# A change to a kernel

A Trainium2 kernel in raw Bass. Each change is traced through the code before it is run; then its result is given, and at the end why.

## The inputs

From the reference program:

~~~python
kernel_name = 'mk_gps_d1_gnn_r8_82fce6'
~~~

The reference program's inputs, by name, type and shape:

~~~text
x: float32 [6250, 256]
src: int32 [106250]
dst: int32 [106250]
edge_attr_16: float32 [106250, 16]
L0_gnn_W1: float32 [256, 256]
L0_gnn_att_src1: float32 [8, 32]
L0_gnn_att_dst1: float32 [8, 32]
L0_gnn_W_e1: float32 [16, 256]
L0_gnn_att_e1: float32 [8, 32]
L0_gnn_b1: float32 [256]
L0_gnn_W2: float32 [256, 256]
L0_gnn_att_src2: float32 [8, 32]
L0_gnn_att_dst2: float32 [8, 32]
L0_gnn_W_e2: float32 [16, 256]
L0_gnn_att_e2: float32 [8, 32]
L0_gnn_b2: float32 [256]
L0_mix_W_qkv: float32 [256, 768]
L0_mix_b_qkv: float32 [768]
L0_mix_W_out: float32 [256, 256]
L0_mix_b_out: float32 [256]
L0_ffn_router_w1: float32 [256, 128]
L0_ffn_router_b1: float32 [128]
L0_ffn_router_w2: float32 [128, 6]
L0_ffn_router_b2: float32 [6]
L0_ffn_expert_w1: float32 [6, 256, 256]
L0_ffn_expert_b1: float32 [6, 256]
L0_ffn_expert_w2: float32 [6, 256, 256]
L0_ffn_expert_b2: float32 [6, 256]
L0_ffn_expert_w3: float32 [6, 256, 256]
L0_ffn_expert_b3: float32 [6, 256]
~~~

## The kernel

This version passes the check below. Parts that the changes do not touch are left out, as marked.

~~~python
from contextlib import ExitStack
import numpy as np
import concourse.bass as bass
from concourse import mybir
F32 = mybir.dt.float32
BF16 = mybir.dt.bfloat16
I32 = mybir.dt.int32
U32 = mybir.dt.uint32
ALU = mybir.AluOpType
ACT = mybir.ActivationFunctionType
AX = mybir.AxisListType
P = 128
N = 6250
E = 106250
F = 256
H = 8
# ... lines 17 to 21 left out
GT = P // H
NG = -(-E // (P * GT))
T = NG * GT
EP = T * P
ROW = F + 2 * H
L = 2 * T
NFIX = -(-T // P)
# ... lines 29 to 33 left out
CH = 2 * P
# ... lines 35 to 39 left out
def clear_semaphores(nc, sems):
# ... lines 41 to 46 left out
def build(nc, x, src_t, dst_t, dst_g, first_row, last_row, edge_b, W1, as1, ad1, We1, ae1, b1, W2, as2, ad2, We2,
          ae2, b2, Wqkv, bqkv, Wout, bout, rw1, rb1, rw2, rb2, ew1, eb1, ew2, eb2, ew3, eb3, out):
    with ExitStack() as top:
        def sb(name, shape, dt=F32, ctx=top):
            return ctx.enter_context(nc.sbuf_tensor(name, shape, dt))
        def pb(name, shape, ctx):
            return ctx.enter_context(nc.psum_tensor(name, shape, F32))
        def sem(name, ctx):
# ... lines 55 to 60 stand in the diff
        same = sb("same", [P, NG, P + 1], BF16)
        ends = sb("ends", [P, NG, 2, 2])
        begins = sb("begins", [P, L + 1], BF16)
        ends_sep = sb("ends_sep", [P, L + 1], BF16)
        ends_same = sb("ends_same", [P, L + 1], BF16)
        parts = sb("parts", [P, T, 2, 2])
        src_sb = sb("src_sb", [P, T + GT], I32)
        rel = sb("rel", [P, T])
# ... lines 69 to 74 stand in the diff
        wedge = sb("wedge", [P, 2, H, H])
        gbias = sb("gbias", [P, 2, 2])
        wq = sb("wq", [P, 2, F])
        bq = sb("bq", [P, F])
        vw = sb("vw", [P, 2, F])
# ... lines 80 to 82 left out
        prepare(nc, sb, pb, sem, locals())
        blocks(nc, sb, pb, sem, locals())
        for layer in range(2):
            edges(nc, sb, pb, sem, locals())
            join(nc, sb, pb, sem, locals())
        node = nc.dram_tensor("node", (NP, MW), F32).ap()
        mid = nc.dram_tensor("mid", (NP, MW), F32).ap()
# ... lines 90 to 95 left out
        front(nc, sb, pb, sem, locals())
        dispatch(nc, sb, pb, sem, locals())
        experts(nc, sb, pb, sem, locals())
def prepare(nc, sb, pb, sem, v):
    ident, sep, same = v["ident"], v["sep"], v["same"]
    begins, ends_sep, ends_same, fix_rows = v["begins"], v["ends_sep"], v["ends_same"], v["fix_rows"]
    src_sb, rel, islast, first_sb = v["src_sb"], v["rel"], v["islast"], v["first_sb"]
    row_iota, hsel = v["row_iota"], v["hsel"]
    wext, wedge, gbias = v["wext"], v["wedge"], v["gbias"]
    wq, bq, vw, bvw, cst = v["wq"], v["bq"], v["vw"], v["bvw"], v["cst"]
    with ExitStack() as ctx:
        def tmp(name, shape, dt=F32):
            return sb(name, shape, dt, ctx)
        dst_sb = tmp("dst_sb", [P, T], I32)
        first_b = tmp("first_b", [P, T], I32)
        last_b = tmp("last_b", [P, T], I32)
        dg = tmp("dg", [P, NG, P], I32)
        pcol = tmp("pcol", [P, 1], I32)
# ... lines 114 to 123 left out
        means = tmp("means", [P, 4])
        wv = tmp("wv", [P, 2, F])
        wvT = tmp("wvT", [P, 2, F])
        wo = tmp("wo", [P, 2, F])
        bv = tmp("bv", [P, 2])
# ... lines 129 to 134 stand in the diff
        s_in = sem("prep_in", ctx)
        s_iota = sem("prep_iota", ctx)
        s_same = sem("prep_same", ctx)
        s_sep = sem("prep_sep", ctx)
        s_ready = sem("prep_ready", ctx)
# ... lines 140 to 146 stand in the diff
            loads.append((to, of))
        load(dst_sb[:], v["dst_t"])
        load(src_sb[:, 0:T], v["src_t"])
        load(first_b[:], v["first_row"].broadcast_to((P, T)))
        load(last_b[:], v["last_row"].broadcast_to((P, T)))
        load(first_sb[:], v["first_row"])
        for b in range(NFIX):
            n = min(P, T - b * P)
            load(fix_rows[0:n, b:b + 1], v["first_row"][:, b * P:b * P + n].rearrange("a p -> p a"))
        for k in range(GT):
            load(dg[H * k:H * k + H], v["dst_g"][:, k, :].unsqueeze(0).broadcast_to((H, NG, P)))
        for l in range(2):
            W, a_s, a_d, W_e, a_e = ((v[f"{n}{l + 1}"]) for n in ("W", "as", "ad", "We", "ae"))
            load(wext[:, :, l, 0:F], W.rearrange("(a p) f -> p a f", p=P))
            for j, a in enumerate((a_s, a_d, a_e)):
                load(att[:, 3 * l + j, :], a.rearrange("(a h) c -> a (h c)", a=1).broadcast_to((P, F)))
# ... lines 163 to 168 left out
        load(bq[:], bqkv[:, 0:F].broadcast_to((P, F)))
        load(wv[:], Wqkv[:, 2 * F:3 * F].rearrange("(a p) f -> p a f", p=P))
        load(wo[:], v["Wout"].rearrange("(a p) f -> p a f", p=P))
        load(bo[:], v["bout"].rearrange("(a f) -> a f", a=1).broadcast_to((P, F)))
        for a in range(2):
            load(bv[:, a:a + 1], v["bqkv"].rearrange("(a p b) -> a p b", p=P, b=1)[4 + a])
        @block.sync
        def _(sp):
            for to, of in loads[0::2]:
                sp.dma_start(to, of).then_inc(s_in, 16)
        @block.scalar
# ... lines 180 to 185 stand in the diff
            nc.gpsimd.iota(irow[:], pattern=[[1, P]], base=0, channel_multiplier=0).then_inc(s_iota, 1)
            nc.gpsimd.iota(ihead[:].rearrange("p a (h c) -> p a h c", c=C), pattern=[[4, 2], [1, 4], [0, C]],
                           base=0, channel_multiplier=0).then_inc(s_iota, 1)
            nc.gpsimd.memset(cst[:, 0:1], -0.5)
            nc.gpsimd.memset(cst[:, 1:2], 0.5)
            nc.gpsimd.memset(cst[:, 2:4], 0.0)
            nc.gpsimd.memset(ones[:], 1.0).then_inc(s_iota, 1)
            pool.wait_ge(s_same, 1)
            nc.gpsimd.tensor_scalar(sep[:], same[:], BIG, -BIG, ALU.mult, ALU.add).then_inc(s_sep, 1)
        @block.vector
        def _(vec):
            vec.wait_ge(s_iota, 4)
            nc.vector.tensor_single_scalar(bits[:, 0:1], pcol[:], 3, ALU.logical_shift_right)
# ... lines 199 to 204 stand in the diff
            nc.vector.tensor_copy(bitsf[:, 0:3], bits[:])
            vec.drain()
            nc.vector.tensor_scalar(ident[:], row_iota[:], bitsf[:, 3:4], None, ALU.is_equal)
            nc.vector.tensor_scalar(bmask[:], row_iota[:, 0:H], bitsf[:, 2:3], None, ALU.is_equal)
            nc.vector.tensor_scalar(hsel[:], headf[:], bitsf[:, 1:2], None, ALU.is_equal)
            vec.wait_ge(s_in, 16 * len(loads))
            nc.vector.tensor_tensor(rel[:], dst_sb[:], first_b[:], ALU.subtract)
            nc.vector.tensor_tensor(islast[:], dst_sb[:], last_b[:], ALU.is_equal)
            nc.vector.memset(src_sb[:, T:T + GT], 0)
# ... lines 214 to 219 left out
            nc.vector.tensor_tensor(begins[:, 2:L:2], first_b[:, 1:T], last_b[:, 0:T - 1], ALU.not_equal)
            nc.vector.tensor_tensor(same[:, :, 1:P], dg[:, :, 1:P], dg[:, :, 0:P - 1], ALU.is_equal).then_inc(s_same, 1)
# ... lines 222 to 224 left out
            for l in range(2):
                for j, to in ((0, wext[:, :, l, F:F + H]), (1, wext[:, :, l, F + H:ROW])):
                    nc.vector.tensor_tensor(prod[:], wext[:, :, l, 0:F],
                                            att[:, 3 * l + j, :].unsqueeze(1).broadcast_to((P, 2, F)), ALU.mult)
# ... lines 229 to 235 left out
                nc.vector.tensor_tensor(wedge[:, l], we_h[:, l, :].unsqueeze(1).broadcast_to((P, H, H)),
                                        bmask[:].unsqueeze(2).broadcast_to((P, H, H)), ALU.mult)
# ... lines 238 to 247 left out
            nc.vector.memset(means[:, 3:4], 0.0).then_inc(s_ready, 1)
            vec.wait_ge(s_t, 1)
            nc.vector.tensor_copy(wvT[:], tp[:].rearrange("p (b f) -> p b f", b=2)).then_inc(s_tc, 1)
            vec.wait_ge(s_mm, 1)
            nc.vector.tensor_copy(vw[:], mm0[:].rearrange("p (b f) -> p b f", b=2))
            nc.vector.tensor_tensor(bvw[:], mm1[:, 0:F], bo[:], ALU.add)
        @block.tensor
        def _(pe):
            pe.wait_ge(s_ready, 1)
            for b in range(2):
# ... lines 258 to 263 stand in the diff
                    nc.tensor.matmul(mm0[:, a * F:a * F + F], wvT[:, b, a * P:a * P + P], wo[:, b, :],
                                     start=(b == 0), stop=(b == 1))
            for b in range(2):
                last = nc.tensor.matmul(mm1[:, 0:F], bvb[:, b, :], wo[:, b, :], start=(b == 0), stop=(b == 1))
            last.then_inc(s_mm, 1)
def blocks(nc, sb, pb, sem, v):
    ident, wext, cst = v["ident"], v["wext"], v["cst"]
    vw, kvw, x = v["vw"], v["kvw"], v["x"]
    table = v["table"][0]
    with ExitStack() as ctx:
        def tmp(name, shape, dt=F32):
            return sb(name, shape, dt, ctx)
# ... lines 276 to 303 left out
        turn = pb("turn", [P, 512], ctx)
        ps_row = [pb(f"ps_row{b}", [P, 512], ctx) for b in range(2)]
        ps_k = pb("ps_k", [P, 512], ctx)
        ps_kx = [pb(f"ps_kx{a}", [P, 512], ctx) for a in range(2)]
        ps_end = pb("ps_end", [P, 512], ctx)
        names = ("w_in", "x0", "x1", "mv", "rstd", "xn", "turned", "copied", "rectified", "row", "rowc", "k", "kc", "k2", "k2r",
                 "kx", "out0", "out1", "setup", "fin", "fins", "finp", "mask")
        s = {n: sem("blk_" + n, ctx) for n in names}
        ctx.callback(clear_semaphores, nc, list(s.values()))
        block = ctx.enter_context(nc.Block())
        def run(eng, step):
            for n in range(5):
                step(n, n % 4, n // 2)
            with eng.Fori(1, NCH // 4 - 1) as i:
                for k in range(1, 5):
                    step(4 * i + k, k % 4, 2 * i + k // 2)
            for n in range(NCH - 4, NCH):
                step(n, n % 4, n // 2, more=n < NCH - 1)
        @block.sync
        def _(sp):
            sp.dma_start(wk[:], v["Wqkv"][:, F:2 * F].rearrange("(a p) f -> p a f", p=P)).then_inc(s["w_in"], 16)
            sp.dma_start(bk[:], v["bqkv"].rearrange("(a f) -> a f", a=1)[:, F:2 * F].broadcast_to((P, F))).then_inc(s["w_in"], 16)
# ... lines 326 to 328 left out
            def fetch(n, q):
                sp.wait_ge(s["xn"], n + 1)
                sp.dma_start(xb[:, q], x[bass.ds(n * CH, CH), :].rearrange("(b p) f -> p b f", p=P)).then_inc(s[f"x{q}"], 16)
# ... lines 332 to 336 left out
        def _(pool):
            nc.gpsimd.iota(inode[:], pattern=[[P, NB]], base=0, channel_multiplier=1).then_inc(s["mask"], 1)
            with pool.Fori(0, NCH) as n:
                pool.wait_ge(s["mv"], n + 1)
                nc.gpsimd.tensor_tensor(rstd[:], epsb[:], cst[:, 0:1].broadcast_to((P, 2)), ALU.pow).then_inc(s["rstd"], 1)
            pool.wait_ge(s["fin"], 1)
            nc.gpsimd.tensor_tensor(inv[:], norm[:], cst[:, 1:2].broadcast_to((P, 2)), ALU.pow).then_inc(s["finp"], 1)
        @block.vector
        def _(vec):
# ... lines 346 to 378 left out
            def centre(n):
                vec.wait_ge(s["k"], n + 1)
                nc.vector.tensor_tensor(kc[:], ps_k[:].rearrange("p (b f) -> p b f", b=2),
                                        bk[:].unsqueeze(1).broadcast_to((P, 2, F)), ALU.add).then_inc(s["kc"], 1)
            def keys(n, q):
# ... lines 384 to 388 left out
                nc.vector.tensor_tensor(inv[:], inv[:], nmask[:, bass.ds(2 * n, 2)], ALU.mult)
# ... lines 390 to 395 left out
            def step(n, u, h, more=True):
                q = u % 2
                if more:
                    moments(1 - q, h + q)
                centre(n)
                if more:
                    normalise(n + 1, (u + 1) % 4)
                keys(n, q)
            moments(0, 0)
            normalise(0, 0)
            run(vec, step)
# ... lines 407 to 428 left out
        def _(act):
            def copy(n):
# ... lines 431 to 433 left out
                nc.scalar.activation(xnT[:], turn[:].rearrange("p (a n) -> p a n", a=2), ACT.Copy).then_inc(s["copied"], 1)
# ... lines 435 to 443 left out
            def rows(n, q, h):
# ... lines 445 to 447 left out
                for b in range(2):
                    op = nc.scalar.activation(row[:, q, b, :], ps_row[b][:, 0:ROW], ACT.Copy)
                op.then_inc(s["rowc"], 1)
                act.wait_ge(s["rowc"], n + 1)
                act.dma_start(table[bass.ds(n * CH, CH), :].rearrange("(b p) f -> p b f", p=P), row[:, q]
                              ).then_inc(s[f"out{q}"], 16)
            def step(n, u, h, more=True):
                squares(n)
                if more:
                    copy(n + 1)
                rows(n, u % 2, h)
                if more:
                    rectify(n + 1)
# ... lines 461 to 463 left out
            run(act, step)
# ... lines 465 to 467 left out
        def _(pe):
            def turns(n, u):
# ... lines 470 to 472 left out
                for a in range(2):
                    for b in range(2):
                        op = nc.tensor.transpose(turn[:, a * CH + b * P:a * CH + b * P + P], xn[:, u, b, a * P:a * P + P], ident[:])
# ... lines 476 to 503 left out
            def step(n, u, h, more=True):
                key_products(n)
                if not isinstance(n, int) or n > 0:
                    sums(n - 1, (u + 3) % 4, first=isinstance(n, int) and n == 1)
                if more:
                    turns(n + 1, (u + 1) % 4)
                row_products(n)
# ... lines 511 to 514 left out
            run(pe, step)
# ... lines 516 to 518 left out
            for b in range(2):
                for a in range(2):
                    nc.tensor.transpose(ps_end[:, b * F + a * P:b * F + a * P + P], kxs[:, a, b * P:b * P + P], ident[:])
            for a in range(2):
                nc.tensor.transpose(ps_k[0:1, a * P:a * P + P], kxs[:, a, F:F + 1], ident[:])
# ... lines 524 to 533 left out
def edges(nc, sb, pb, sem, v):
    layer = v["layer"]
    ident, acc, sep, same, ends = v["ident"], v["acc"], v["sep"], v["same"], v["ends"]
    parts, src_sb, rel, islast = v["parts"], v["src_sb"], v["rel"], v["islast"]
    first_sb, row_iota, wedge = v["first_sb"], v["row_iota"], v["wedge"]
    table = v["table"][layer]
    with ExitStack() as ctx:
        def tmp(name, shape, dt=F32):
            return sb(f"e{layer}_{name}", shape, dt, ctx)
        idx = tmp("idx", [P, 2, GT], I32)
        rows = [tmp(f"rows{q}", [P, GT, ROW]) for q in range(2)]
        win = tmp("win", [P, 2, GT, H])
# ... lines 546 to 551 stand in the diff
        peak = tmp("peak", [P, P])
        seg = tmp("seg", [P, P])
        less = tmp("less", [P, P])
        tot = tmp("tot", [P, P])
        prob = tmp("prob", [P, P])
# ... lines 557 to 566 stand in the diff
        ctx.callback(clear_semaphores, nc, [*s.values(), s_on])
        block = ctx.enter_context(nc.Block())
        def plain(eng):
            eng.wait_ge(s_on, 1)
        @block.sync
        def _(sp):
            first = [sp.alloc_register(f"e{layer}_sp{k}") for k in range(GT)]
            def fetch(g, q):
                sp.wait_ge(s["scores"], g + 1)
                plain(sp)
                sp.reg_load(first, first_sb[0:1, bass.ds(g * GT, GT)])
                for k in range(GT):
# ... lines 579 to 584 stand in the diff
        @block.gpsimd
        def _(pool):
            pool.sem_inc(s_on, 1)
            def gather(g, q):
                pool.wait_ge(s["idx"], g + 1)
                for k in range(GT):
                    pool.wait_ge(s["msg"], 16 * g + k + 1)
                    pool.nop(nofuse=True)
                    nc.gpsimd.indirect_dma_start(
                        out=rows[q][:, k, :], out_offset=None, in_=table,
                        in_offset=bass.IndirectOffsetOnAxis(ap=idx[:, q, k:k + 1], axis=0)).then_inc(s[f"rows{q}"], 16)
            with pool.Fori(0, NG // 2) as i:
                for q in range(2):
# ... lines 598 to 612 stand in the diff
                vec.wait_ge(s["sum"], 16 * g + 16 + k - 3)
                nc.vector.tensor_tensor(
                    msg[:, k % 4, :].rearrange("p (h c) -> p h c", c=C),
                    rows[q][:, k, 0:F].rearrange("p (h c) -> p h c", c=C),
                    ps_pr[q][:, H * k:H * k + H].unsqueeze(2).broadcast_to((P, H, C)), ALU.mult).then_inc(s["msg"], 1)
            def indices(g, q):
                nc.vector.tensor_copy(idx[:, q, :], src_sb[:, bass.ds(g * GT, GT)]).then_inc(s["idx"], 1)
            def leaky(g, q, i, more=True):
# ... lines 621 to 623 left out
                vec.wait_ge(s["scores"], g + 3)
# ... lines 625 to 629 left out
            def highest(g):
                nc.vector.tensor_copy(sepg[:], sep[:, bass.ds(g, 1), :].rearrange("p a b -> p (a b)"))
# ... lines 632 to 635 left out
            def less_highest(g):
# ... lines 637 to 639 left out
                nc.vector.tensor_copy(ends[:, bass.ds(g, 1), :, 0:1].rearrange("p a b c -> p (a b c)"), seg[:, 0:P:P - 1])
            def running(g, q):
                vec.wait_ge(s["ex"], g + 2)
                nc.vector.tensor_tensor_scan(run[q], same[:, bass.ds(g, 1), 0:P].rearrange("p a b -> p (a b)"), ex[q],
                                             0.0, ALU.mult, ALU.add)
                vec.drain()
            def whole(g, q):
                nc.vector.tensor_tensor_scan(tot[:, ::-1], sepg[:, 1:P + 1][:, ::-1], run[q][:, ::-1], -BIG, ALU.add, ALU.max)
                vec.drain()
                nc.vector.tensor_copy(ends[:, bass.ds(g, 1), :, 1:2].rearrange("p a b c -> p (a b c)"), tot[:, 0:P:P - 1])
                nc.vector.tensor_single_scalar(run[q], tot[:], 1e-16, ALU.add)
                vec.drain()
            def inverse(q):
                nc.vector.reciprocal(seg[:], run[q])
                vec.drain()
            def probability(g, q):
                if not isinstance(g, int) or g > 0:
                    vec.wait_ge(s["probT"], g)
                nc.vector.tensor_tensor(prob[:], ex[q], seg[:], ALU.mult).then_inc(s["prob"], 1)
            def step(g, q, i, softmax=True, ahead=True):
                n, p = g + 1, 1 - q
# ... lines 661 to 669 stand in the diff
                        highest(n)
# ... lines 671 to 677 stand in the diff
                        whole(n, p)
                    if softmax and k == 12:
                        inverse(p)
# ... lines 681 to 698 stand in the diff
            running(0, 0)
# ... lines 700 to 705 stand in the diff
            step(NG - 2, 0, NG // 2 - 1, ahead=False)
            step(NG - 1, 1, NG // 2 - 1, softmax=False, ahead=False)
# ... lines 708 to 716 stand in the diff
            def window(g, k, at):
                act.wait_ge(s["window"], 16 * g + k + 1)
                act.wait_ge(s["sum"], 16 * g + 16 + k + 1)
                plain(act)
# ... lines 721 to 757 stand in the diff
                        pe.wait_ge(s["less"], g)
                    pe.wait_ge(s[f"win{q}"], 256 * i + 256)
                    pe.wait_ge(s[f"eattr{q}"], 16 * i + 16)
                    for a in range(2):
# ... lines 762 to 774 stand in the diff
            def turn_prob(g, q):
                pe.wait_ge(s["prob"], g + 1)
                nc.tensor.transpose(ps_pr[q][:, 0:P], prob[:], ident[:]).then_inc(s["probT"], 1)
            def total(g, q, k):
                pe.wait_ge(s["msg"], 16 * g + 32 + k + 1)
                pe.wait_ge(s["taken"], 16 * g + k + 1)
                for a in range(2):
                    op = nc.tensor.matmul(ps_sum[k % 4][:, a, 0:WIN], msg[:, k % 4, a * P:a * P + P], hot[:, q, k, :],
                                          start=(a == 0), stop=True, skip_group_check=True)
                op.then_inc(s["sum"], 1)
            def step(g, q, i, softmax=True, ahead=True):
# ... lines 786 to 806 stand in the diff
            ahead_of_all(0, 4)
            turn_alpha(0)
            turn_prob(0, 0)
            ahead_of_all(1, 3)
            with pe.Fori(0, NG // 2 - 1) as i:
                step(2 * i, 0, i)
                step(2 * i + 1, 1, i)
            step(NG - 2, 0, NG // 2 - 1, ahead=False)
            step(NG - 1, 1, NG // 2 - 1, softmax=False, ahead=False)
def join(nc, sb, pb, sem, v):
    layer, acc, ends, parts = v["layer"], v["acc"], v["ends"], v["parts"]
    ident, hsel, wext, gbias, fix_rows = v["ident"], v["hsel"], v["wext"], v["gbias"], v["fix_rows"]
    begins, sep, same = v["begins"], v["ends_sep"], v["ends_same"]
    result = v["table"][1] if layer == 0 else v["conv"]
    WIDTH = ROW if layer == 0 else F
    FUNC = ACT.Relu if layer == 0 else ACT.Identity
    Q = L // 4
    with ExitStack() as ctx:
        def tmp(name, shape, dt=F32):
            return sb(f"j{layer}_{name}", shape, dt, ctx)
# ... lines 827 to 830 left out
        ex, weight = fwd, mx
        inv = tmp("inv", [H, T])
        a = tmp("a", [P, L])
        b = tmp("b", [P, L])
        total = tmp("total", [P, 2, T])
        hT = tmp("hT", [P, 2, 2, CH])
        fixT = tmp("fixT", [P, 2, T])
        row = tmp("row", [P, 2, 2, WIDTH])
        fix = tmp("fix", [P, NFIX, WIDTH])
        ps = [pb(f"j{layer}_{q}", [P, 512], ctx) for q in range(4)]
        ps_row = [[pb(f"j{layer}_row{q}{k}", [P, 512], ctx) for k in range(2)] for q in range(2)]
        names = ("pick", "picked", "less", "ex", "weight", "inv", "spread", "taken", "total", "hT", "row", "rowc",
                 "out0", "out1", "fixT", "fix", "fixc", "put", "on")
        s = {n: sem(f"j{layer}_{n}", ctx) for n in names}
# ... lines 845 to 847 left out
        def _(sp):
            def store(n, q):
                sp.wait_ge(s["rowc"], n + 3)
                sp.dma_start(result[bass.ds(n * CH, CH), :].rearrange("(b p) f -> p b f", p=P), row[:, q]
# ... lines 852 to 857 left out
        def _(pool):
            pool.wait_ge(s["out0"], 16 * (HALF + 1))
            pool.wait_ge(s["out1"], 16 * HALF)
            for f in range(NFIX):
                n = min(P, T - f * P)
                pool.wait_ge(s["fixc"], f + 1)
                nc.gpsimd.indirect_dma_start(
                    out=result, out_offset=bass.IndirectOffsetOnAxis(ap=fix_rows[0:n, f:f + 1], axis=0),
                    in_=fix[0:n, f, :], in_offset=None).then_inc(s["put"], 16)
            pool.wait_ge(s["put"], 16 * NFIX)
        @block.tensor
        def _(pe):
            def pick(what, f):
# ... lines 871 to 873 left out
                for k in range(4):
                    m = H * (4 * f + k)
                    op = nc.tensor.matmul(ps[f][0:H, 2 * NG * k:2 * NG * k + 2 * NG], ident[:, m:m + H], ends[:, :, :, what],
                                          start=True, stop=True, skip_group_check=True)
                op.then_inc(s["pick"], 1)
            def spread(of, half, f, bank):
                nc.tensor.matmul(ps[bank][:, 0:Q], hsel[0:H, half, :], of[:, f * Q:f * Q + Q], start=True, stop=True
                                 ).then_inc(s["spread"], 1)
            def project(n, q):
                pe.wait_ge(s["hT"], n + 1)
                pe.wait_ge(s["rowc"], n + 1)
                for k in range(2):
                    for h in range(2):
                        if layer == 0:
                            op = nc.tensor.matmul(ps_row[q][k][:, 0:ROW], hT[:, q, h, k * P:k * P + P], wext[:, h, 1, :],
                                                  start=(h == 0), stop=(h == 1))
                        else:
                            op = nc.tensor.transpose(ps_row[q][k][:, h * P:h * P + P], hT[:, q, h, k * P:k * P + P], ident[:])
# ... lines 892 to 917 left out
            for f in range(NFIX):
                n = min(P, T - f * P)
# ... lines 920 to 925 left out
                for h in range(2):
                    if layer == 0:
                        op = nc.tensor.matmul(ps_row[slot][k][0:n, 0:ROW], fixT[:, h, f * P:f * P + n], wext[:, h, 1, :],
                                              start=(h == 0), stop=(h == 1))
                    else:
                        op = nc.tensor.transpose(ps_row[slot][k][0:n, h * P:h * P + P], fixT[:, h, f * P:f * P + n], ident[:])
                op.then_inc(s["fix"], 1)
        @block.scalar
        def _(act):
            def entries(t):
                return t.rearrange("p (g f k e) -> p f k g e", g=NG, f=4, k=4)
            def picked(what, f):
                act.wait_ge(s["pick"], 4 * what + f + 1)
                nc.scalar.activation(entries((mx, sm)[what][:])[:, f],
                                     ps[f][0:H, 0:Q].rearrange("p (k g e) -> p k g e", k=4, e=2), ACT.Copy
                                     ).then_inc(s["picked"], 1)
            def biased(n, q):
                act.wait_ge(s["row"], n + 1)
                act.wait_ge(s["on"], 1)
                for h in range(2):
                    op = nc.scalar.activation(hT[:, q, h, :], acc[:, h, bass.ds(n * CH, CH)], FUNC,
                                              bias=gbias[:, layer, h:h + 1])
                op.then_inc(s["hT"], 1)
            def rows(n, q, i):
# ... lines 950 to 952 left out
                for k in range(2):
                    op = nc.scalar.activation(row[:, q, k, :], ps_row[q][k][:, 0:WIDTH], ACT.Copy)
# ... lines 955 to 968 left out
            nc.scalar.activation(ex[:], top[:], ACT.Exp).then_inc(s["ex"], 1)
# ... lines 970 to 972 left out
            for h in range(2):
                act.wait_ge(s["total"], h + 1)
                op = nc.scalar.activation(fixT[:, h, :], total[:, h, :], FUNC, bias=gbias[:, layer, h:h + 1])
            op.then_inc(s["fixT"], 1)
            for f in range(NFIX):
                n = min(P, T - f * P)
                slot, k = divmod(f % 4, 2)
                act.wait_ge(s["fix"], f + 1)
                nc.scalar.activation(fix[0:n, f, :], ps_row[slot][k][0:n, 0:WIDTH], ACT.Copy).then_inc(s["fixc"], 1)
        @block.vector
        def _(vec):
# ... lines 984 to 990 left out
            vec.wait_ge(s["ex"], 1)
            nc.vector.tensor_tensor(weight[:], ex[:], sm[:], ALU.mult)
# ... lines 993 to 1002 left out
            for half in range(2):
                for f in range(4):
                    vec.wait_ge(s["spread"], 4 * half + f + 1)
                    nc.vector.tensor_tensor(
                        a[:, f * Q:f * Q + Q].rearrange("p (t e) -> p t e", e=2),
                        ps[f][:, 0:Q].rearrange("p (t e) -> p t e", e=2),
# ... lines 1009 to 1018 left out
            for half in range(2):
                for f in range(2):
                    vec.wait_ge(s["spread"], 8 + 2 * half + f + 1)
                    op = nc.vector.tensor_tensor(total[:, half, f * Q:f * Q + Q], total[:, half, f * Q:f * Q + Q],
                                                 ps[2 * half + f][:, 0:Q], ALU.mult)
                op.then_inc(s["total"], 1)
def run_chunks(eng, step):
    for n in range(-2, 5):
        step(n, 0, n)
    with eng.Fori(1, NCH // 4 - 1) as i:
        for k in range(1, 5):
            step(4 * i + k, i, k)
    for n in range(NCH - 4, NCH + 2):
        step(n, 0, n)
def there(n):
    return not isinstance(n, int) or 0 <= n < NCH
def front(nc, sb, pb, sem, v):
    ident, cst, wq, bq, vw, bvw, kvw = (v[k] for k in ("ident", "cst", "wq", "bq", "vw", "bvw", "kvw"))
    logits, x, conv, node = (v[k] for k in ("logits", "x", "conv", "node"))
    ew, eb, eb3 = v["ew"], v["eb"], v["eb3b"]
    with ExitStack() as ctx:
        def tmp(name, shape, dt=F32):
            return sb("f_" + name, shape, dt, ctx)
# ... lines 1042 to 1061 left out
        ps_x, ps_q2, ps_y, ps_q, ps_m, ps_r = (pb("f_ps_" + n, [P, 512], ctx) for n in ("x", "q2", "y", "q", "m", "r"))
# ... lines 1063 to 1065 left out
        s = {n: sem("f_" + n, ctx) for n in names}
# ... lines 1067 to 1072 left out
        later += [(eb3[:], v["eb3"].rearrange("(a e) f -> a e f", a=1).broadcast_to((P, NEXP, F)))]
        small = [(rw1[:], v["rw1"].rearrange("(a p) f -> p a f", p=P)),
                 (rb1[:], v["rb1"].rearrange("(p b) -> p b", b=1)), (rw2[:], v["rw2"]),
                 (rb2[:], v["rb2"].rearrange("(a f) -> a f", a=1).broadcast_to((P, NEXP)))]
# ... lines 1077 to 1080 left out
        def _(sp):
            def step(n, i, k):
                if isinstance(n, int) and 0 <= n < 5:
                    for to, of in later[n::5]:
                        sp.dma_start(to, of).then_inc(s["w_in"], 16)
                if there(n + 2):
                    q, at = (k + 2) % 2, (n + 2) * CH
                    sp.wait_ge(s["base"], n + 3)
                    sp.dma_start(xb[:, q], x[bass.ds(at, CH), :].rearrange("(b p) f -> p b f", p=P)).then_inc(s[f"x{q}"], 16)
                    sp.dma_start(cb[:, q], conv[bass.ds(at, CH), :].rearrange("(b p) f -> p b f", p=P)).then_inc(s[f"c{q}"], 16)
                if there(n - 1):
                    sp.wait_ge(s["x2"], n)
                    sp.dma_start(node[bass.ds((n - 1) * CH, CH), 0:F].rearrange("(b p) f -> p b f", p=P), x2[:, (k - 1) % 4]
                                 ).then_inc(s[f"x2{(k - 1) % 4}"], 16)
                    sp.wait_ge(s["yn"], n)
                    sp.dma_start(node[bass.ds((n - 1) * CH, CH), F:2 * F].rearrange("(b p) f -> p b f", p=P), yn[:, (k - 1) % 2]
                                 ).then_inc(s[f"y{(k - 1) % 2}"], 16)
# ... lines 1098 to 1105 left out
        def _(pool):
            def step(n, i, k):
                m, q, u = n + 2, (k + 2) % 2, (k + 2) % 4
                if there(m):
                    pool.wait_ge(s["eps"], m + 1)
                    nc.gpsimd.tensor_tensor(rstd[:, 0], eps[:, 0], cst[:, 0:1].broadcast_to((P, 2)), ALU.pow).then_inc(s["rstd"], 1)
                if there(n + 1):
                    pool.wait_ge(s["qss"], n + 2)
                    nc.gpsimd.tensor_tensor(qs[:, 4:6], qs[:, 2:4], cst[:, 1:2].broadcast_to((P, 2)), ALU.pow).then_inc(s["qsr"], 1)
                if there(m):
                    pool.wait_ge(s["xn"], m + 1)
                    if not isinstance(m, int):
                        pool.wait_ge(s[f"x2{u}"], 16 * (i + (k + 2) // 4))
                    elif m >= 4:
                        pool.wait_ge(s[f"x2{u}"], 16 * (m // 4))
                    nc.gpsimd.tensor_tensor(x2[:, u], xb[:, q], xn[:], ALU.add)
                    pool.drain()
                    pool.wait_ge(s[f"c{q}"], 16 * (2 * i + (k + 2) // 2) + 16)
                    nc.gpsimd.tensor_tensor(x2[:, u], x2[:, u], cb[:, q], ALU.add)
                    pool.drain()
                    nc.gpsimd.tensor_tensor(x2[:, u], x2[:, u], bvw[:].unsqueeze(1).broadcast_to((P, 2, F)), ALU.add
                                            ).then_inc(s["base"], 1)
                if there(n):
                    pool.wait_ge(s["eps2"], n + 1)
                    nc.gpsimd.tensor_tensor(rstd[:, 1], eps[:, 1], cst[:, 0:1].broadcast_to((P, 2)), ALU.pow).then_inc(s["rstd2"], 1)
            run_chunks(pool, step)
        @block.vector
        def _(vec):
# ... lines 1134 to 1146 left out
            def step(n, i, k):
# ... lines 1148 to 1153 left out
                if there(n + 1):
                    vec.wait_ge(s["q"], n + 2)
                    nc.vector.tensor_tensor(qc[:], ps_q[:].rearrange("p (b f) -> p b f", b=2),
                                            bq[:].unsqueeze(1).broadcast_to((P, 2, F)), ALU.add).then_inc(s["qc"], 1)
                if there(n - 2):
                    vec.wait_ge(s["lg"], n - 1)
                    nc.vector.tensor_tensor(logits[:, bass.ds(2 * n - 4, 2), :],
                                            ps_r[:, CH:CH + 2 * NEXP].rearrange("p (b e) -> p b e", b=2),
                                            rb2[:].unsqueeze(1).broadcast_to((P, 2, NEXP)), ALU.add).then_inc(s["lgc"], 1)
# ... lines 1163 to 1200 left out
        def _(act):
            def turned(ps, to, wait, at, done):
                act.wait_ge(s[wait], at)
                nc.scalar.activation(to, ps[:].rearrange("p (a m) -> p a m", a=2), ACT.Copy).then_inc(s[done], 1)
            def step(n, i, k):
                if there(n):
                    turned(ps_q2, q2T[:], "qt", n + 1, "qtc")
                if there(n + 1):
                    act.wait_ge(s["qc"], n + 2)
                    if there(n):
                        act.wait_ge(s["qt"], n + 1)
                    for b in range(2):
                        nc.scalar.activation(q2[:, b, :], qc[:, b, :], ACT.Square, accum_out=qs[:, b:b + 1])
                    act.drain()
                    for b in range(2):
                        op = nc.scalar.activation(q4[:, b, :], q2[:, b, :], ACT.Square, accum_out=qs[:, 2 + b:3 + b])
                    op.then_inc(s["qss"], 1)
                if there(n + 2):
                    if there(n):
                        act.wait_ge(s["mix"], n + 1)
                    turned(ps_x, xnT[:, k % 2], "xt", n + 4, "xtc")
                if there(n - 1):
                    turned(ps_y, yT[:], "yt", n, "ytc")
                    act.wait_ge(s["rh"], n)
                    nc.scalar.activation(rhT[:], ps_r[:, 0:CH], ACT.Relu, bias=rb1[:]).then_inc(s["rhc"], 1)
# ... lines 1226 to 1230 left out
        def _(pe):
# ... lines 1232 to 1236 left out
            def step(n, i, k):
# ... lines 1238 to 1289 left out
def dispatch(nc, sb, pb, sem, v):
    row_iota, logits, node = v["row_iota"], v["logits"], v["node"]
    who, owner = v["who"], v["owner"]
    RING = 3
    NQ = -(-NR // 4)
    with ExitStack() as ctx:
        def tmp(name, shape, dt=F32):
            return sb("d_" + name, shape, dt, ctx)
# ... lines 1298 to 1307 left out
        pcol = tmp("pcol", [P, 1], I32)
        pcolf = tmp("pcolf", [P, 2])
# ... lines 1310 to 1335 left out
        s_iota, s_less, s_ex, s_gap, s_e, s_sel, s_ps, s_hot, s_scaled, s_used, s_who, s_weight, s_stored = (
            sem("d_" + n, ctx) for n in ("iota", "less", "ex", "gap", "e", "sel", "ps", "hot", "scaled", "used", "who",
# ... lines 1338 to 1342 left out
        def _(sp):
            sp.wait_ge(s_weight, 1)
            sp.dma_start(node.rearrange("(b p) f -> p b f", p=P)[:, :, 2 * F:MW], weight[:]).then_inc(s_stored, 16)
            sp.wait_ge(s_stored, 16)
        @block.gpsimd
        def _(pool):
            nc.gpsimd.iota(pcol[:], pattern=[[0, 1]], base=0, channel_multiplier=1).then_inc(s_iota, 1)
            nc.gpsimd.iota(nodei[:], pattern=[[P, NB]], base=1, channel_multiplier=1).then_inc(s_iota, 1)
            nc.gpsimd.iota(it[:], pattern=[[TH, 2], [1, TH]], base=0, channel_multiplier=0).then_inc(s_iota, 1)
# ... lines 1352 to 1382 left out
        def _(vec):
# ... lines 1384 to 1402 left out
            vec.wait_ge(s_iota, 3)
# ... lines 1404 to 1479 left out
            for c in range(NQ):
                n, q, at = of_chunk(c), c % RING, 4 * c
# ... lines 1482 to 1487 left out
                nc.vector.tensor_tensor(
                    lane[:, q, 0:2 * n, :], row_iota[:].unsqueeze(1).broadcast_to((P, 2 * n, P)),
                    halff[:, 0, at:at + n, :].rearrange("p b j -> p (b j)").unsqueeze(2).broadcast_to((P, 2 * n, P)),
                    ALU.is_equal).then_inc(s_hot, 1)
# ... lines 1492 to 1507 left out
def experts(nc, sb, pb, sem, v):
    ident, node, mid, out = v["ident"], v["node"], v["mid"], v["out"]
# ... lines 1510 to 1513 left out
    with ExitStack() as ctx:
        def tmp(name, shape, dt=F32):
            return sb("x_" + name, shape, dt, ctx)
# ... lines 1517 to 1529 left out
        s = {n: sem("x_" + n, ctx) for n in names}
# ... lines 1531 to 1538 left out
        def _(pool):
            nc.gpsimd.memset(z[:, 0, :], 0.0).then_inc(s["on"], 1)
            def fetch(t, of):
# ... lines 1542 to 1544 left out
                nc.gpsimd.indirect_dma_start(
                    out=y[:, u, :], out_offset=None, in_=of,
                    in_offset=bass.IndirectOffsetOnAxis(ap=who[:, t:t + 1], axis=0)).then_inc(s[f"y{u}"], 16)
            def fetch_sums(t):
                nc.gpsimd.indirect_dma_start(
                    out=z[:, t - TH, :], out_offset=None, in_=mid,
                    in_offset=bass.IndirectOffsetOnAxis(ap=who[:, t:t + 1], axis=0)).then_inc(s["z"], 16)
# ... lines 1552 to 1601 left out
        def _(vec):
            regs = [vec.alloc_register(f"x_vec{k}") for k in range(RY + 2)]
            def weights(k, e):
                nc.vector.tensor_copy(w[:, k % 2].rearrange("p m a f -> p m (a f)"),
                                      ew[:, 0:2, bass.ds(e, 1)].rearrange("p m e a f -> p m (e a f)")).then_inc(s["w"], 1)
# ... lines 1607 to 1721 left out
        for part in ("w1", "b1", "w2", "b2") + (("w3", "b3") if to == "e" else ()):
# ... lines 1723 to 1733 left out
~~~

## The check

Each version is built for the chip and then run in the instruction-level simulator with its race detector on. The run must end, and the outputs must be finite and agree with the reference within bounds. A version can fail by a data race, a semaphore race, a deadlock, NaN or inf, wrong values, a read of memory that it has not written, or a refusal by the build. The simulator fills memory that was never written with NaN and refuses most reads of bytes that still belong to an earlier tile. The race detector takes semaphore waits and drains, with what follows from them, as order. Queue order serves between TensorE's matmuls and transposes, except in the row-tile case below; on another engine it does not order a compute instruction's write after an earlier compute instruction's read, whatever the distance. It also counts as data races, when nothing orders them, two engines on one PSUM bank and 32-partition quadrant, reads included; two matmuls from different row tiles of one tiling mode into one bank and quadrant; and two Pool instructions in which different Q7 cores both read or both write the same 16 partitions, the cores being counted from each operand's start partition. A wait on an engine's compute instruction covers its earlier compute instructions. Most reads of SBUF or PSUM bytes last written under another tensor's name are refused, padding included.

## Change 1, to the kernel above

~~~diff
--- before.py
+++ after.py
@@ -55,6 +55,7 @@
             return ctx.enter_context(nc.semaphore(name))
         table = [nc.dram_tensor(f"table{l}", (NP, ROW), F32).ap() for l in range(2)]
         conv = nc.dram_tensor("conv", (NP, F), F32).ap()
+        rel_rows = nc.dram_tensor("rel_rows", (T, P), F32).ap()
         ident = sb("ident", [P, P])
         acc = sb("acc", [P, 2, NP])
         sep = sb("sep", [P, NG, P + 1], BF16)
@@ -69,6 +70,7 @@
         islast = sb("islast", [P, T])
         first_sb = sb("first_sb", [1, T], I32)
         row_iota = sb("row_iota", [P, P])
+        pcolf = sb("pcolf", [P, 1])
         fix_rows = sb("fix_rows", [P, NFIX], I32)
         hsel = sb("hsel", [P, 2, P])
         wext = sb("wext", [P, 2, 2, ROW])
@@ -129,6 +131,8 @@
         bvb = tmp("bvb", [P, 2, P])
         ones = tmp("ones", [P, P])
         bo = tmp("bo", [P, F])
+        relT = tmp("relT", [P, NFIX, P])
+        rt = [pb(f"prep_r{b}", [P, 512], ctx) for b in range(2)]
         tp = pb("prep_t", [P, 512], ctx)
         mm0 = pb("prep_m0", [P, 512], ctx)
         mm1 = pb("prep_m1", [P, 512], ctx)
@@ -140,7 +144,9 @@
         s_t = sem("prep_transposed", ctx)
         s_tc = sem("prep_copied", ctx)
         s_mm = sem("prep_product", ctx)
-        ctx.callback(clear_semaphores, nc, [s_in, s_iota, s_same, s_sep, s_ready, s_t, s_tc, s_mm])
+        s_rel = sem("prep_rel", ctx)
+        s_stored = sem("prep_stored", ctx)
+        ctx.callback(clear_semaphores, nc, [s_in, s_iota, s_same, s_sep, s_ready, s_t, s_tc, s_mm, s_rel, s_stored])
         block = ctx.enter_context(nc.Block())
         loads = []
         def load(to, of):
@@ -180,6 +186,18 @@
         def _(act):
             for to, of in loads[1::2]:
                 act.dma_start(to, of).then_inc(s_in, 16)
+            full = T // P
+            act.wait_ge(s_rel, 2)
+            for b in range(2):
+                n = min(4, full - 4 * b)
+                nc.scalar.activation(relT[:, 4 * b:4 * b + n, :], rt[b][:, 0:n * P].rearrange("p (b e) -> p b e", b=n), ACT.Copy
+                                     ).then_inc(s_rel, 1)
+            nc.scalar.activation(relT[0:T - full * P, full, :], rt[1][0:T - full * P, (full - 4) * P:(full - 3) * P], ACT.Copy
+                                 ).then_inc(s_rel, 1)
+            act.wait_ge(s_rel, 5)
+            act.dma_start(v["rel_rows"][0:full * P, :].rearrange("(b p) e -> p b e", p=P), relT[:, 0:full, :]).then_inc(s_stored, 16)
+            act.dma_start(v["rel_rows"][full * P:T, :], relT[0:T - full * P, full, :]).then_inc(s_stored, 16)
+            act.wait_ge(s_stored, 32)
         @block.gpsimd
         def _(pool):
             nc.gpsimd.iota(pcol[:], pattern=[[0, 1]], base=0, channel_multiplier=1).then_inc(s_iota, 1)
@@ -199,6 +217,7 @@
             nc.vector.tensor_single_scalar(bits[:, 1:2], pcol[:], 7, ALU.bitwise_and)
             nc.vector.tensor_single_scalar(bits[:, 2:3], pcol[:], 4, ALU.logical_shift_right)
             nc.vector.tensor_copy(bitsf[:, 3:4], pcol[:])
+            nc.vector.tensor_copy(v["pcolf"][:], pcol[:])
             nc.vector.tensor_copy(row_iota[:], irow[:])
             nc.vector.tensor_copy(headf[:], ihead[:])
             vec.drain()
@@ -258,6 +277,11 @@
                 for a in range(2):
                     last = nc.tensor.transpose(tp[:, b * F + a * P:b * F + a * P + P], wv[:, a, b * P:b * P + P], ident[:])
             last.then_inc(s_t, 1)
+            for b in range(NFIX):
+                n = min(P, T - b * P)
+                last = nc.tensor.transpose(rt[b // 4][0:n, b % 4 * P:b % 4 * P + P], rel[:, b * P:b * P + n], ident[:])
+                if b % 4 == 3 or b == NFIX - 1:
+                    last.then_inc(s_rel, 1)
             pe.wait_ge(s_tc, 1)
             for a in range(2):
                 for b in range(2):
@@ -546,6 +570,7 @@
         eattr = tmp("eattr", [P, 2, 2, P])
         hot = tmp("hot", [P, 2, GT, WIN])
         hotT = tmp("hotT", [P, 4, P])
+        relb = tmp("relb", [P, 2, GT, P])
         sepg = tmp("sepg", [P, P + 1], BF16)
         al = tmp("al", [P, P])
         lr = tmp("lr", [P, P])
@@ -557,10 +582,11 @@
         msg = tmp("msg", [P, 4, F])
         ps_al = pb(f"e{layer}_ps_al", [P, 512], ctx)
         ps_pr = [pb(f"e{layer}_ps_pr{q}", [P, 512], ctx) for q in range(2)]
-        ps_hot = pb(f"e{layer}_ps_hot", [P, 512], ctx)
-        ex, run, iota = ([ps[:, P * c:P * c + P] for ps in ps_pr] for c in (1, 2, 3))
+        const = pb(f"e{layer}_const", [P, 512], ctx)
+        ex, run = ([ps[:, P * c:P * c + P] for ps in ps_pr] for c in (1, 2))
+        iota, pcol = const[:, 0:P], const[:, P:P + 1]
         ps_sum = [pb(f"e{layer}_ps_sum{q}", [P, 2, F], ctx) for q in range(4)]
-        names = ("idx", "rows0", "rows1", "win0", "win1", "eattr0", "eattr1", "hot", "hotT", "hotTc",
+        names = ("idx", "rows0", "rows1", "win0", "win1", "eattr0", "eattr1", "rel0", "rel1", "hotT", "part",
                  "scores", "leaky", "turned", "less", "ex", "prob", "probT", "msg", "sum", "window", "taken")
         s = {n: sem(f"e{layer}_{n}", ctx) for n in names}
         s_on = sem(f"e{layer}_on", ctx)
@@ -579,6 +605,8 @@
                     at = sp.snap(first[k], min_val=0, max_val=N)
                     sp.dma_start(win[:, q, k, :], table[bass.ds(at, P), F + H:ROW]).then_inc(s[f"win{q}"], 16)
                 sp.dma_start(eattr[:, q], v["edge_b"][:, bass.ds(g * 2, 2), :]).then_inc(s[f"eattr{q}"], 16)
+                sp.dma_start(relb[:, q], v["rel_rows"][bass.ds(g * GT, GT), :].unsqueeze(0).broadcast_to((P, GT, P))
+                             ).then_inc(s[f"rel{q}"], 16)
             with sp.Fori(0, NG // 2) as i:
                 for q in range(2):
                     fetch(2 * i + q, q)
@@ -598,15 +626,22 @@
                     gather(2 * i + q, q)
         @block.vector
         def _(vec):
-            def one_hots(g, q, r, at):
+            def one_hots(g, q, r, i):
                 if not isinstance(g, int) or g > 1:
                     vec.wait_ge(s["sum"], 16 * g + 4 * r - 12)
+                if r == 0:
+                    vec.wait_ge(s[f"rel{q}"], 16 * i + 16)
                 plain(vec)
-                nc.vector.tensor_copy(hot[:, q, 4 * r:4 * r + 4, P:P + 1],
-                                      islast[:, bass.ds(g * GT + 4 * r, 4)].unsqueeze(2))
-                nc.vector.tensor_tensor(hot[:, q, 4 * r:4 * r + 4, 0:P], iota[at].unsqueeze(1).broadcast_to((P, 4, P)),
-                                        rel[:, bass.ds(g * GT + 4 * r, 4)].unsqueeze(2).broadcast_to((P, 4, P)),
-                                        ALU.is_equal).then_inc(s["hot"], 1)
+                if r == 3:
+                    nc.vector.tensor_copy(hot[:, q, :, P:P + 1], islast[:, bass.ds(g * GT, GT)].unsqueeze(2))
+                nc.vector.tensor_tensor(hot[:, q, 4 * r:4 * r + 4, 0:P], iota.unsqueeze(1).broadcast_to((P, 4, P)),
+                                        rel[:, bass.ds(g * GT + 4 * r, 4)].unsqueeze(2).broadcast_to((P, 4, P)), ALU.is_equal)
+                if r == 0:
+                    vec.wait_ge(s["scores"], g + 2)
+                else:
+                    vec.wait_ge(s["part"], 3 * g + r)
+                nc.vector.tensor_tensor(hotT[:], relb[:, q, 4 * r:4 * r + 4, :], pcol.unsqueeze(2).broadcast_to((P, 4, P)),
+                                        ALU.is_equal).then_inc(s["hotT"], 1)
             def message(g, q, k):
                 if k == 0:
                     vec.wait_ge(s["probT"], g + 1)
@@ -661,9 +696,9 @@
                 for k in range(GT):
                     message(g, q, k)
                     if softmax and k == 1:
-                        one_hots(n, p, 3, q)
+                        one_hots(n, p, 3, None)
                     if ahead and k == 5:
-                        one_hots(g + 2, q, 0, q)
+                        one_hots(g + 2, q, 0, i + 1)
                     if softmax and k == 6:
                         leaky(n, p, i if p == 1 else i + 1, more=ahead)
                     if softmax and k == 7:
@@ -671,7 +706,7 @@
                     if softmax and k == 8:
                         less_highest(n)
                     if ahead and k == 9:
-                        one_hots(g + 2, q, 1, q)
+                        one_hots(g + 2, q, 1, i + 1)
                     if softmax and k == 10:
                         running(n, p)
                     if softmax and k == 11:
@@ -681,18 +716,16 @@
                     if softmax and k == 13:
                         probability(n, p)
                     if ahead and k == 14:
-                        one_hots(g + 2, q, 2, q)
+                        one_hots(g + 2, q, 2, i + 1)
             vec.sem_inc(s["msg"], 32)
             vec.wait_ge(s_on, 1)
-            for q in range(2):
-                nc.vector.tensor_copy(iota[q], row_iota[:])
+            nc.vector.tensor_copy(iota, row_iota[:])
+            nc.vector.tensor_copy(pcol, v["pcolf"][:])
             vec.drain()
             indices(0, 0)
             indices(1, 1)
             for r in range(4):
                 one_hots(0, 0, r, 0)
-            for r in range(3):
-                one_hots(1, 1, r, 1)
             leaky(0, 0, 0)
             highest(0)
             less_highest(0)
@@ -700,6 +733,8 @@
             whole(0, 0)
             inverse(0)
             probability(0, 0)
+            for r in range(3):
+                one_hots(1, 1, r, 0)
             with vec.Fori(0, NG // 2 - 1) as i:
                 step(2 * i, 0, i)
                 step(2 * i + 1, 1, i)
@@ -708,9 +743,6 @@
         @block.scalar
         def _(act):
             first = [act.alloc_register(f"e{layer}_act{k}") for k in range(GT)]
-            def hot_copy(g, r):
-                act.wait_ge(s["hotT"], 4 * g + r + 1)
-                nc.scalar.activation(hotT[:], ps_hot[:].rearrange("p (k e) -> p k e", k=4), ACT.Copy).then_inc(s["hotTc"], 1)
             def exps(g, q):
                 act.wait_ge(s["less"], g + 1)
                 nc.scalar.activation(ex[q], less[:], ACT.Exp).then_inc(s["ex"], 1)
@@ -721,37 +753,24 @@
                 nc.scalar.activation(acc[:, :, bass.ds(at[k], P)], ps_sum[k % 4][:, :, 0:P], ACT.Copy).then_inc(s["window"], 1)
                 nc.scalar.activation(parts[:, bass.ds(g * GT + k, 1)].rearrange("p t a b -> p (t a) b"),
                                      ps_sum[k % 4][:, :, 0:P + 1:P], ACT.Copy).then_inc(s["taken"], 1)
-            def step(g, q, softmax=True, ahead=True):
+            def step(g, q, softmax=True):
                 act.reg_load(first, first_sb[0:1, bass.ds(g * GT, GT)])
                 at = [act.snap(first[k], min_val=0, max_val=N) for k in range(GT)]
                 for k in range(GT):
                     window(g, k, at)
-                    if softmax and k == 1:
-                        hot_copy(g + 1, 3)
                     if softmax and k == 8:
                         exps(g + 1, 1 - q)
-                    if ahead and k in (5, 9, 14):
-                        hot_copy(g + 2, {5: 0, 9: 1, 14: 2}[k])
             act.sem_inc(s["window"], 1)
             act.sem_inc(s["taken"], 4)
             act.sem_inc(s["ex"], 1)
-            for r in range(4):
-                hot_copy(0, r)
             exps(0, 0)
-            for r in range(3):
-                hot_copy(1, r)
             with act.Fori(0, NG // 2 - 1) as i:
                 step(2 * i, 0)
                 step(2 * i + 1, 1)
-            step(NG - 2, 0, ahead=False)
-            step(NG - 1, 1, softmax=False, ahead=False)
+            step(NG - 2, 0)
+            step(NG - 1, 1, softmax=False)
         @block.tensor
         def _(pe):
-            def turn_hot(g, q, r):
-                pe.wait_ge(s["hot"], 4 * g + r + 1)
-                for k in range(4):
-                    op = nc.tensor.transpose(ps_hot[:, k * P:k * P + P], hot[:, q, 4 * r + k, 0:P], ident[:])
-                op.then_inc(s["hotT"], 1)
             def scores(g, q, r, i):
                 if r == 0:
                     if not isinstance(g, int) or g > 0:
@@ -762,13 +781,12 @@
                         nc.tensor.matmul(ps_al[:, 64 * a:64 * a + 64], eattr[:, q, a, :],
                                          wedge[:, layer].rearrange("p b h -> p (b h)"), start=(a == 0), stop=False,
                                          skip_group_check=True)
-                pe.wait_ge(s["hotTc"], 4 * g + r + 1)
+                pe.wait_ge(s["hotT"], 4 * g + r + 1)
                 for k in range(4):
                     m = H * (4 * r + k)
                     op = nc.tensor.matmul(ps_al[:, m:m + H], hotT[:, k, :], win[:, q, 4 * r + k, :], start=False,
                                           stop=(r == 3 and k == 3), skip_group_check=True)
-                if r == 3:
-                    op.then_inc(s["scores"], 1)
+                op.then_inc(s["scores" if r == 3 else "part"], 1)
             def turn_alpha(g):
                 pe.wait_ge(s["leaky"], g + 1)
                 nc.tensor.transpose(ps_al[:, P:2 * P], lr[:], ident[:]).then_inc(s["turned"], 1)
@@ -786,21 +804,16 @@
                 n, p, m, j = g + 1, 1 - q, g + 2, i + 1
                 for k in range(GT):
                     total(g, q, k)
-                    if softmax and k == 1:
-                        turn_hot(n, p, 3)
                     if softmax and k == 2:
                         scores(n, p, 3, None)
                     if softmax and k == 6:
                         turn_alpha(n)
                     if ahead and k in (9, 10, 15):
                         scores(m, q, {9: 0, 10: 1, 15: 2}[k], j)
-                    if ahead and k in (5, 9, 14):
-                        turn_hot(m, q, {5: 0, 9: 1, 14: 2}[k])
                     if softmax and k == 13:
                         turn_prob(n, p)
             def ahead_of_all(g, rounds):
                 for r in range(rounds):
-                    turn_hot(g, g, r)
                     scores(g, g, r, 0)
             pe.sem_inc(s["sum"], 16)
             pe.sem_inc(s["scores"], 2)
~~~

### Trace

1. Hunks in order.
 - build: DRAM `rel_rows` (T,P) and SBUF `pcolf` [P,1].
 - prepare: SBUF `relT`, PSUM `rt[0..1]`, semaphores `s_rel`, `s_stored`. ACT copies `rt` to `relT` and stores it, DVE fills `pcolf`, PE transposes `rel`.
 - edges tiles: `relb` [P,2,GT,P]; bank `const` replaces `ps_hot` and holds `iota` and `pcol`; semaphores `rel0/rel1/part` replace `hot/hotTc`.
 - SP: one more DMA per group.
 - DVE: `one_hots` now builds `hotT`, the islast column is written only at r=3, and the prologue is reordered.
 - ACT: `hot_copy` is gone.
 - PE: `turn_hot` is gone, `scores` waits on `hotT` and increments `part` or `scores`.

2. Constants. NG = 52 and T = 832, so NFIX = 7, full = 6 and the remainder is 64. In PE's loop, b=0..3 fill `rt[0]` and b=4..6 fill `rt[1]`; `last.then_inc(s_rel, 1)` fires at b=3 and b=6, giving 2. ACT waits for 2, then copies n=4, then n=min(4,2)=2 into `relT[:, 4:6]`, then `rt[1][0:64, 256:384]` into `relT[0:64, 6, :]`, which gives 5. Block 6 was transposed into columns 2·128 = 256 on partitions 0:64, so nothing unwritten is read. `act.wait_ge(s_rel, 5)` precedes both DMAs, and `act.wait_ge(s_stored, 32)` ends the block. Rows 0:768 and 768:832 cover all of T.

3. Is `rel` ready for PE? It is written on DVE before the memset that increments `s_ready`, and PE starts with `pe.wait_ge(s_ready, 1)`, which covers DVE's earlier instructions. `ident` is ordered the same way. `pcolf` reads `pcol` after `vec.wait_ge(s_iota, 4)`. Prepare holds 2+3 = 5 PSUM banks; PE writes and ACT reads of `rt` are separated by the wait for 2.

4. Do the values match? `relT[p,b,e]` = rel[e, 128b+p], stored under "(b p) e", so `rel_rows[t,e]` = rel[e,t]. `relb` holds that row on every partition, and `hotT[w,k,e]` = (rel[e,t]==w) with `pcol` = w. That is the transpose of `hot[e,w]` = (iota[w]==rel[e,t]), as before. The integers are small and exact in fp32.

5. Operands. Both `one_hots` compares take one PSUM input (`iota` or `pcol`) and one from SBUF, with output in SBUF; the PSUM page warns only of two PSUM inputs. The writes into `const` are fp32. Broadcasts: [P,1,1] to (P,4,P) and [P,1,P] to (P,4,P). `const` is written in columns 0:129, then `vec.drain()`; only DVE touches that bank, so no collision arises. Edges banks: 1+2+1+4 = 8.

6. Space, since `relb` adds 2·16·128·4 = 16384 bytes. NCH = 25 by the loop shape, so NP = 6400 is inferred.
 - Top level: acc 51200, sep and same 26832, ends 832, three L+1 tiles 9990, parts 13312, src_sb 3392, rel, islast and first_sb 9984, row_iota and ident 1024, fix_rows 28, hsel 1024, wext 4352, wedge 512, gbias 16, wq 2048, bq 1024, vw 2048, pcolf 4.
 - That is 127622. Lines 80 to 82 are left out. `bvw`, `cst` and `kvw` are the names used but not declared elsewhere before edges; about 1024+16+2048 gives 130710.
 - Edges: idx 128, rows 34816, win 1024, eattr 2048, hot 16512 (WIN taken as 129), hotT 2048, relb 16384, sepg 258, seven tiles 3584, msg 4096, which is 80898.
 - Total 211608, plus roughly 230 of padding to 32 bytes, gives about 211840. The SBUF page's usable space is about 208 KiB. It fits by about 1.1 KiB, with the sizes in lines 80 to 82 unseen.

7. `relb` reuse. `fetch(g,q)` waits for scores ≥ g+1. PE starts scores at 2, so g=2 needs 3, which is `scores(0,·,3)` done. That matmul waited for hotT 4, the increment on DVE's last `relb[:,0]` read for group 0. For group g the same chain holds from g-2. The DVE wait `16 * i + 16` at r=0: group g+2 is called with i+1, its place in slot q, so slot 0's group 2 waits for 32. One DMA per slot is in flight, so no other increment can meet it. r=1..3 follow on DVE in order.

8. `hotT` is one buffer. At r=0 DVE waits for scores ≥ g+2: for g=1 that is 3, `scores(0,3)` done; for g=51 it is 53 = 2+51. At r≥1 it waits for part ≥ 3g+r; PE adds three per group, so `scores(g,r-1)` makes exactly 3g+r. Every overwrite therefore follows PE's last read. PE waits for hotT ≥ 4g+r+1, and DVE adds four per group.

9. `hot` lost its semaphore: does PE's `total` still follow the write? `total` waits for msg ≥ 16g+32+k+1. Group g's four rounds precede `message(g,·)` in DVE program order, and the wait covers earlier DVE instructions. The islast column of all 16 tiles is written at r=3 after sum ≥ 16g = 16+16(g-2)+16, meaning all of `total(g-2)` is finished. Group 0 gets r=3 in the prologue, group 1 at step 0 k=1, group 51 at step 50 k=1.

10. Deadlock, prologue. DVE runs `one_hots(0,0..3)` in turn with PE's `ahead_of_all(0,4)`. Then leaky, less, exp and prob run against `turn_alpha(0)` and `turn_prob(0,0)`; only then comes `one_hots(1,..)`, matching PE's `ahead_of_all(1,3)`. The old place before `leaky` would have blocked at r=1: part ≥ 4 needs `scores(1,0)`, behind `turn_alpha(0)`. The moved loop avoids that.

11. Deadlock, middle step g, with n=g+1 and m=g+2.
 - DVE k=1 needs part 3n+3, from PE k=15 of step g-1; that has its hotT from DVE k=14 of that step.
 - PE k=2 then runs `scores(n,3)`.
 - DVE k=5 needs scores m+2 (PE k=2), sum 16g+20 (`total(g,3)`) and the rel DMA, released by `scores(g,3)`.
 - PE k=9 needs less ≥ m, given by DVE k=8, and hotT from k=5.
 - DVE k=9 issues message 9 first, so PE passes `total(9)`, then `scores(m,0)` gives part 3m+1.
 - PE k=10 waits for message 10, issued after that.
 - DVE k=14 needs part 3m+2 from PE k=10 and `total(g,11)`.
 - ACT's `exps` at k=8 needs less n+1, with `total(8)` fed by message 8.
 No cycle appears; the last two steps drop the ahead rounds on DVE and PE alike.

12. Removed ACT work: `hot_copy` used only `ps_hot`, `hotT` and its two semaphores; `ps_hot` and `hotTc` are gone, and `hotT` is now written and signalled by DVE. `exps` still waits on `less`. Moving `iota` out of `ps_pr` removes DVE reads of those banks and adds none.

13. Weighing: no ordering fault found. The riskiest new access is the reused single `hotT`, closed by `vec.wait_ge(s["part"], 3 * g + r)` and the scores wait. The remaining doubt is the narrow SBUF total with three declarations unseen. The forecast is a pass.

Verdict before the run: it passes the check (chance of passing: 84 in 100).

### Result

The version passed the check. It also gave the right result on a Trainium2 chip.

## Why change 1 passed

A near version deadlocked:

~~~text
DeadlockException: Deadlock detected!
simulate(): machine quiescent with 14 timeline(s) still parked — deadlock:
  Core 0: DVE waits for PE, PE waits for DVE.
  The program has branches, so an instruction said to be still to come may never run.
  Core 0: DVE is stuck at I-2088 (TensorTensor, kernel.py:643): e0_part (Sem143) is 3 and must be >= 4. PE I-3723 (Matmult, kernel.py:787) would add 1, but comes 8 instructions after I-3711, where PE is stuck; 8 more instructions would add to it.
[cut]
~~~

From that version to this one:

~~~diff
--- before.py
+++ after.py
@@ -727,6 +727,4 @@
             for r in range(4):
                 one_hots(0, 0, r, 0)
-            for r in range(3):
-                one_hots(1, 1, r, 0)
             leaky(0, 0, 0)
             highest(0)
@@ -736,4 +734,6 @@
             inverse(0)
             probability(0, 0)
+            for r in range(3):
+                one_hots(1, 1, r, 0)
             with vec.Fori(0, NG // 2 - 1) as i:
                 step(2 * i, 0, i)
~~~

The easiest place to break it is DVE's prologue. `hotT`, a single buffer before and after, is now written by DVE itself: for r≥1 `one_hots` blocks on `vec.wait_ge(s["part"], 3 * g + r)`, and only PE's `scores(g, g, r - 1)` supplies that count. PE's prologue order is `ahead_of_all(0, 4)`, `turn_alpha(0)`, `turn_prob(0, 0)`, `ahead_of_all(1, 3)`. This version keeps DVE in step by placing `one_hots(1, 1, r, 0)` after `probability(0, 0)`, so group 0's `leaky` and `prob` counts are issued before DVE can block on group 1.

The near version has that loop before `leaky(0, 0, 0)`. Group 0 leaves `part` at 3. At g=1, r=1 DVE needs 3·1+1 = 4, as the message says: "e0_part (Sem143) is 3 and must be >= 4". The missing increment, from I-3723, lies 8 instructions past I-3711, where PE is stuck. I-3711 is likely `turn_alpha(0)`, waiting for `leaky`, which DVE had not reached.

The deciding rule comes from the code: a wait must not stand ahead, on its engine, of work that the other engine needs before it can signal. The old loop could stand early because its waits did not depend on PE's scores of the same group; hot pieces were written to separate slices of `hot`.

The trace in hindsight. Step 10 decided it: it named the earlier place of the loop, the threshold part ≥ 4 and the block behind `turn_alpha(0)`, which the near run shows. Step 11 carried the same check through the middle steps, and steps 7 to 9 closed reuse of `relb`, `hotT` and `hot`. Recounted: 3n+3, m+2, 16g+20 and 3m+2 hold, and so does the byte sum of 211608. Step 6 rested on lines 80 to 82, left out, and on an inferred NP of 6400; the result settles that the build fits.

To carry over. When a change moves the writing of a buffer that serves successive rounds to another engine and adds a wait on its consumer's count, walk both engines' prologues in program order and check that nothing the consumer needs before that count stands after the new wait.
